# A change to a kernel

A Trainium2 kernel in raw Bass. Each change is traced through the code before it is run; then its result is given, and at the end why.

## The inputs

The reference program's inputs, by name, type and shape:

~~~text
L0_attn_x: float32 [4, 512, 256]
L0_attn_W_q: float32 [256, 256]
L0_attn_W_k: float32 [256, 256]
L0_attn_W_v: float32 [256, 256]
L0_attn_W_o: float32 [256, 256]
L0_ffn_Wr: float32 [256, 12]
L0_ffn_br: float32 [12]
L0_ffn_w1: float32 [12, 256, 640]
L0_ffn_b1: float32 [12, 640]
L0_ffn_w2: float32 [12, 640, 256]
L0_ffn_b2: float32 [12, 256]
L0_ffn_Wp1: float32 [256, 128]
L0_ffn_bp1: float32 [128]
L0_ffn_Wp2: float32 [128, 1]
L0_ffn_bp2: float32 [1]
L1_attn_kv_k: float32 [32, 128, 256]
L1_attn_kv_v: float32 [32, 128, 256]
L1_attn_Wq: float32 [256, 256]
L1_attn_Wo: float32 [256, 256]
L1_ffn_gate_w: float32 [8, 256]
L1_ffn_w_gate: float32 [8, 256, 176]
L1_ffn_w_up: float32 [8, 256, 176]
L1_ffn_w_down: float32 [8, 176, 256]
L1_ffn_shgate_w: float32 [256]
L1_ffn_shw_gate: float32 [256, 352]
L1_ffn_shw_up: float32 [256, 352]
L1_ffn_shw_down: float32 [352, 256]
~~~

## The kernel

This version passes the check below. Parts that the changes do not touch are left out, as marked.

~~~python
from contextlib import ExitStack
import concourse.bass as bass
from concourse import mybir
F32 = mybir.dt.float32
F32R = mybir.dt.float32r
BF16 = mybir.dt.bfloat16
F16 = mybir.dt.float16
U32 = mybir.dt.uint32
I32 = mybir.dt.int32
ACT = mybir.ActivationFunctionType
ALU = mybir.AluOpType
X = mybir.AxisListType.X
P = 128
D = 256
KD = D // P
NB = 4
S = 512
NT = NB * S // P
TB = S // P
# ... lines 20 to 24 left out
HEADS, DH = 16, 16
KEYS = 4096
NKT = KEYS // P
HG = 4
NG = HEADS // HG
PARTS = 3
QP = 2
SIDE = 3
HALF = 64
ROWS = SIDE * DH + QP
Q_PART = [0, 0, 1]
K_PART = [0, 1, 0]
NP = HG // 2
# ... lines 38 to 44 left out
def build(nc, a, out):
    with ExitStack() as ctx:
        arrivals = ctx.enter_context(ExitStack())
        def sb(name, shape, dt=F32, stack=ctx, side=None):
            return stack.enter_context(nc.sbuf_tensor(name, shape, dt, side=side))
        def sem(name):
            return ctx.enter_context(nc.semaphore(name))
        ps = ctx.enter_context(nc.psum_tensor("banks", [P, 8, 512], F32))
# ... lines 53 to 57 left out
        ident = sb("ident", [P, P])
        xn = sb("xn", [P, TB, D])
        xnT = sb("xnT", [P, KD, S])
        mhalf = sb("mhalf", [P, TB])
        acc = sb("acc", [P, NT, D])
# ... lines 63 to 68 left out
        wot = sb("wot", [P, KD, D])
# ... lines 70 to 101 left out
        def f32(t):
            return t.bitcast(F32)
# ... lines 104 to 130 left out
        def norm_pool(pool, n, L):
            pool.wait_ge(L.var_done, n + 1)
            nc.gpsimd.tensor_tensor(L.rstd[:], L.vareps[:], mhalf[:], ALU.pow).then_inc(L.rstd_done, 1)
# ... lines 134 to 146 left out
        main = Lane("", 0, xn, xnT, ctx)
# ... lines 148 to 180 left out
        with ExitStack() as l0:
# ... lines 182 to 250 left out
            with ExitStack() as at:
# ... lines 252 to 270 left out
                with nc.Fori(0, NB // 2) as b2i:
                    def rows_of(c):
                        return lambda t: x[:, bass.ds(2 * TB * b2i + TB * c + t, 1), :].rearrange("p o d -> p (o d)")
                    with nc.Block() as block:
# ... lines 275 to 293 left out
                        def _(pe):
# ... lines 295 to 300 left out
                            def qkv(L):
                                B = L.bank
# ... lines 303 to 400 left out
                        def _(dve):
# ... lines 402 to 411 left out
                            for L in lanes:
                                for i in range(TB):
                                    dve.wait_ge(L.score_mm, i + 1)
                                    nc.vector.tensor_reduce(L.nmax[:, i:i + 1], ps[:, L.bank + i, :], X, ALU.max,
                                                            negate=True).then_inc(L.nmax_done, 1)
# ... lines 417 to 421 left out
                            for c, L in enumerate(lanes):
                                rows = rows_of(c)
# ... lines 424 to 440 left out
            with ExitStack() as ex:
# ... lines 442 to 514 left out
                with nc.Block() as block:
# ... lines 516 to 570 left out
                    def _(pe):
                        pe.wait_ge(hits_ready, 1)
                        flat = hsum[:].rearrange("p t e -> p (t e)")
# ... lines 574 to 685 left out
                    def _(dve):
# ... lines 687 to 797 left out
                        for b in range(NBLK):
# ... lines 799 to 805 left out
                            if b in KEY_SPLIT:
                                n = KEY_SPLIT[b]
                                dve.wait_ge(keys_high, n + 1)
                                tt(ksp[n % 2][:, 1], kf[n % 2][:], f32(ksp[n % 2][:, 0]), ALU.subtract).then_inc(key_parts, 1)
# ... lines 810 to 822 left out
        xT1 = [xnT] + [sb(f"xT1_{b}", [P, KD, S]) for b in range(1, NB)]
# ... lines 824 to 833 left out
        def store_rows(sp, b, n):
            sp.wait_ge(main.norm_done, TB * (n + b + 1))
            sp.dma_start(normed.rearrange("(t p) d -> p t d", p=P)[:, TB * b:TB * (b + 1), :], xn[:]).then_inc(rows1_out, 16)
        with ExitStack() as l1:
            l1_used = []
            def l1_sems(names):
                made = [l1.enter_context(nc.semaphore(n)) for n in names.split()]
                l1_used.extend(made)
                return made
# ... lines 843 to 861 stand in the diff
                    row = r * HALF + SIDE * DH
                    sp.dma_start(f32(kst[i][row:row + QP]).rearrange("o h c -> o (h c)").rearrange("o (n c) -> o n c", c=P),
                                 ones[0:QP, :].unsqueeze(1).to_broadcast([QP, NP * KEYS // P, P])).then_inc(done, 16)
            def load_keys(sp, i, g, done, cols=slice(0, KEYS)):
                for r in range(2):
                    for s in range(SIDE):
                        src = kparts[K_PART[s]].rearrange("(q a r) c -> a r q c", a=2, r=DH)[r, :, g * NP:(g + 1) * NP, :]
                        sp.dma_start(f32(kst[i][r * HALF + s * DH:r * HALF + (s + 1) * DH, :, cols]), src[:, :, cols]).then_inc(done, 16)
            def load_values(sp, g, h):
                c = (g * HG + h) * DH
                sp.dma_start(vcur[g % 2][:, :, h, 0:DH], a["v"].rearrange("(t p) d -> p t d", p=P)[:, :, c:c + DH]
                             ).then_inc(v_loaded[g % 2], 16)
            def load_queries(sp, i, g):
                for r in range(2):
                    for s in range(SIDE):
# ... lines 877 to 888 stand in the diff
                for r in range(2):
                    rows = slice(r * HALF, r * HALF + SIDE * DH)
                    mm = nc.tensor.matmul(ps[:, base + r, :], qst[i][rows, hp, qt * P:(qt + 1) * P],
                                          keys[rows, hp, kb * 512:(kb + 1) * 512], start=True, stop=True)
# ... lines 893 to 904 stand in the diff
                def half_queries(m):
                    for k in range(KD):
# ... lines 907 to 909 left out
                def take_queries(act, b):
                    for m in range(KD):
# ... lines 912 to 914 left out
                        nc.scalar.copy(qsp[:, 0, m], ps[:, 2 + m, :]).then_inc(q_split, 1)
                        if b >= 2:
                            act.wait_ge(q_left, KD * (b - 1) + m + 1)
                        nc.scalar.copy(qf[:, m, :], ps[:, 2 + m, :]).then_inc(q_taken, 1)
                def leave(eng, ops, b, m):
                    eng.wait_ge(q_split, KD * b + m + 1)
                    eng.wait_ge(q_taken, KD * (b - 1) + m + 1)
                    ops.tensor_tensor(qsp[:, 1, m], qf[:, m], f32(qsp[:, 0, m]), ALU.subtract).then_inc(q_left, 1)
# ... lines 923 to 933 left out
                hp, gp, ephi, phi = (sb(n, [P, NB], F32, qs) for n in ("hp", "gp", "ephi", "phi"))
                phi_mm, ephi_done, fac_done, scaled = l1_sems("phi_mm ephi_done fac_done scaled")
                keys_in1, = l1_sems("keys_in1")
# ... lines 937 to 940 left out
                with nc.Block() as block:
                    @block.sync
                    def _(sp):
# ... lines 944 to 946 left out
                        for b in range(NB):
                            store_queries(sp, b)
                            if b == 1:
                                for h in range(HG):
                                    load_values(sp, 0, h)
                        sp.wait_ge(q_stored, 16 * KD * NB)
# ... lines 953 to 961 stand in the diff
                        for b in range(1, NB):
                            tiles = slice(TB * b, TB * (b + 1))
                            nc.gpsimd.tensor_scalar(acc[:, tiles, :], acc[:, tiles, :], fac[:, b:b + 1], None, ALU.mult).then_inc(scaled, 1)
                            pool.wait_ge(scaled, b)
                            nc.gpsimd.tensor_tensor(x[:, tiles, :], x[:, tiles, :], acc[:, tiles, :], ALU.add).then_inc(x_done, 1)
# ... lines 967 to 974 left out
                    def _(pe):
# ... lines 976 to 983 left out
                        pe.wait_ge(main.taken, KD)
                        half_queries(0)
                        half_queries(1)
                        pe.wait_ge(keys_in0, 16 * (2 * SIDE + 2))
                        pe.wait_ge(q_loaded[0], 16 * 2 * SIDE)
                        for u in range(NU):
                            if u in PIECE:
# ... lines 991 to 993 left out
                                else:
                                    if i == TB:
                                        pe.wait_ge(main.taken, KD * (b + 1))
# ... lines 997 to 1001 left out
                            if u >= 2:
                                pe.wait_ge(max_taken, u - 1)
                            if u == 4:
                                pe.wait_ge(keys_in1, 16 * 2 * SIDE)
                            max_unit(u, 0, kst[0], 4 + 2 * (u % 2)).then_inc(max_mm, 1)
# ... lines 1007 to 1015 left out
                    def _(dve):
# ... lines 1017 to 1043 left out
                        for m in range(KD):
# ... lines 1045 to 1047 left out
                            nc.vector.tensor_tensor(qsp[:, 1, m], ps[:, 2 + m, :], f32(qsp[:, 0, m]), ALU.subtract).then_inc(q_left, 1)
# ... lines 1049 to 1051 left out
                        for u in range(NU):
# ... lines 1053 to 1055 left out
                            if u in APPLY:
                                apply_of(APPLY[u])
                            dve.wait_ge(max_mm, u + 1)
# ... lines 1059 to 1070 stand in the diff
                for B in range(BATCHES - 1):
                    begin, end = B * NKT - (AHEAD if B else 0), (B + 1) * NKT - AHEAD
# ... lines 1073 to 1095 stand in the diff
            def score_bank(n):
                return n % 3 if n < LAST_SCORE else (n - LAST_SCORE) % WIDE
# ... lines 1098 to 1104 stand in the diff
            with nc.Block() as block:
                @block.sync
                def _(sp):
                    for B in range(BATCHES):
# ... lines 1109 to 1116 stand in the diff
                                sp.wait_ge(score_mm, NKT * HG * B)
                                load_queries(sp, NB - 1, g)
                            if g + 1 < NG:
                                if g == 0:
                                    load_ones(sp, 1, stage_in)
                                load_keys(sp, (g + 1) % 2, g + 1, stage_in)
                            else:
                                sp.dma_start(wgate[:], a["gateT"].rearrange("(k p) e -> p k e", p=P)).then_inc(gate_in, 16)
                                for k in range(KD):
                                    for h, w in enumerate(("wg", "wu")):
                                        sp.dma_start(wgu[:, k, :, h, :], a[w][k * P:(k + 1) * P, 0:E1 * H1].rearrange("p (e h) -> p e h", e=E1)
                                                     ).then_inc(late_in, 16)
                                        sp.dma_start(wsgu[:, k, h, :], a[w][k * P:(k + 1) * P, E1 * H1:E1 * H1 + HS1]).then_inc(late_in, 16)
                                sp.dma_start(wsd[:, 0:SC - 1, :], a["wd"][E1 * H1:E1 * H1 + (SC - 1) * P].rearrange("(c p) d -> p c d", p=P)
                                             ).then_inc(late_in, 16)
                                sp.dma_start(wsd[0:SR, SC - 1, :], a["wd"][E1 * H1 + (SC - 1) * P:E1 * H1 + HS1]).then_inc(late_in, 16)
                        if g + 1 < NG:
# ... lines 1134 to 1142 stand in the diff
                            load_queries(sp, i, g + 1)
                    for b in range(NB - 1):
                        store_rows(sp, b, NB)
                        sp.wait_ge(rows1_out, 16 * (b + 1))
                    sp.wait_ge(late_in, 16 * (4 * KD + 2))
# ... lines 1148 to 1158 stand in the diff
                    units = 0
                    def scores(B, kt, j):
                        g, i = divmod(B, NB)
                        n = (B * NKT + kt) * HG + j
                        if n >= LAST_SCORE + WIDE:
                            pe.wait_ge(exp_done, n - WIDE + 1)
                        elif n >= LAST_SCORE + 3:
                            wait_unit(pe, units - 2)
                            wait_unit(pe, units - 1)
                        elif n >= 3:
                            pe.wait_ge(exp_done, n - 2)
                        rows = slice((j % 2) * HALF, (j % 2) * HALF + ROWS)
                        nc.tensor.matmul(ps[:, score_bank(n), :], kst[g % 2][rows, j // 2, kt * P:(kt + 1) * P], qst[i][rows, j // 2, :],
                                         start=True, stop=True).then_inc(score_mm, 1)
                    def values(G, half):
                        B, kt = divmod(G, NKT)
                        g = B // NB
                        cols = slice(half * S // 2, (half + 1) * S // 2)
                        if half == 0:
                            if kt == 0 and B % NB == 0:
                                pe.wait_ge(v_loaded[g % 2], 16 * HG * (g // 2 + 1))
                            pe.wait_ge(exp_done, HG * (G + 1))
                            if kt == 0 and B:
                                pe.wait_ge(sums_taken, B)
                        for j in range(HG):
                            mm = nc.tensor.matmul(ps[32 * j:32 * j + VC, 7, cols], vcur[g % 2][:, kt, j, :],
                                                  pring[:, (G % 2) * HG + j, cols], start=(kt == 0 and half == 0),
                                                  stop=(kt == NKT - 1 and half == 1), skip_group_check=True)
# ... lines 1187 to 1208 stand in the diff
                                mm = router(bank, b, t)
                        return mm
                    def unit(kind, i, u):
                        nonlocal units
                        base = unit_bank(units)
                        if units >= 2:
                            wait_unit(pe, units - 2)
                        if units >= LAST_UNIT:
                            wait_unit(pe, units - 1)
                        if kind == "max":
                            g = i // NB
                            if u == 0:
                                pe.wait_ge(q_loaded[i % NB], 16 * 2 * SIDE * (g + 1))
                                if i % NB == 0:
                                    pe.wait_ge(stage_in, 16 * (2 * SIDE * g + 2))
# ... lines 1224 to 1236 stand in the diff
                        unit(*e)
                    for G in range(BATCHES * NKT):
                        B, kt = divmod(G, NKT)
                        if kt == 0:
                            pe.wait_ge(rows_in, 16 * 2 * QP * (B + 1))
# ... lines 1242 to 1248 left out
                        scores(B, kt, 2)
                        scores(B, kt, 3)
                        for e in two:
                            unit(*e)
                        if G:
# ... lines 1254 to 1284 stand in the diff
                            act.wait_ge(score_mm, n + 1)
                            if G >= 2 and j == 0:
# ... lines 1287 to 1295 stand in the diff
                    ch = Chain(dve, steps[0])
                    units = 0
# ... lines 1298 to 1367 stand in the diff
                return sb(name, shape, dt, l3)
            def l3_sems(names):
                return [l3.enter_context(nc.semaphore(n)) for n in names.split()]
            (z, ez, zmax, zsum, zrec, probs, top, topi, topf, dtop, etop, tsum, trec, wtop, hit, whit) = choice_buffers(l3, NT, "_1")
            ezs, sgate = s3("ezs", [P, NT]), s3("sgate", [P, NT])
# ... lines 1373 to 1389 left out
            owner_i = s3("owner1_i", [P, NBLK1], I32)
            slot_hot = s3("slot1_hot", [P, PAIRS1, P], F16)
            block_hot = s3("block1_hot", [P, PAIRS1, NBLK1], F16)
            block_both = s3("block1_both", [P, PAIRS1, 2, NBLK1], F16)
            listed = s3("listed1", [P, 2, NBLK1])
# ... lines 1395 to 1401 stand in the diff
            up = [s3(f"up{i}", [P, HS1]) for i in range(2)]
            hs = [s3(f"hs{i}", [P, HS1]) for i in range(2)]
            hT = [s3(f"hT1_{i}", [P, SC, P]) for i in range(2)]
            yo = [s3(f"yo1_{i}", [P, D]) for i in range(YO)]
            yb = [s3(f"yb{b}", [P, TOP1, TB, D]) for b in range(NB)]
            consts_set, wd_in, f_mm, f_taken, z_ready, ez_ready, hits_ready, rank_mm, hot_ready, list_mm = l3_sems(
# ... lines 1408 to 1414 left out
            yb_in = l3_sems(" ".join(f"yb_in{b}" for b in range(NB)))
            stored = sem("stored")
            NU1 = NT + NBLK1
# ... lines 1418 to 1427 stand in the diff
            def wait_h(eng, n):
                if n <= ON_POOL:
                    eng.wait_ge(h_pool, n)
                else:
                    eng.wait_ge(h_dve, n - ON_POOL)
            def wait_hT(eng, n):
                if n <= NT:
                    eng.wait_ge(hT_act, n)
                else:
                    eng.wait_ge(hT_dve, n - NT)
            with nc.Block() as block:
                @block.sync
                def _(sp):
                    for c in range(2):
                        sp.dma_start(wd[:, :, c, :], a["wd"][0:E1 * H1].rearrange("(e c r) d -> c r e d", e=E1, c=2)[c]).then_inc(wd_in, 16)
                    sp.wait_ge(main.norm_done, TB)
                    sp.dma_start(normed.rearrange("(t p) d -> p t d", p=P)[:, TB * LB:TB * NB, :], xn[:]).then_inc(rows1_out, 16)
                    for s in range(YO):
                        sp.wait_ge(y_out[s], 16 * len(range(s, NBLK1, YO)))
                    for b in range(NB):
                        for k in range(TOP1):
                            r0 = k * NB * S + b * S
                            sp.dma_start(yb[b][:, k], placed[r0:r0 + S].rearrange("(t p) d -> p t d", p=P)).then_inc(yb_in[b], 16)
# ... lines 1451 to 1456 left out
                def _(pool):
                    nc.gpsimd.iota(upto_i[:], pattern=[[1, P]], base=0, channel_multiplier=0).then_inc(consts_set, 1)
                    nc.gpsimd.iota(token_i[:], pattern=[[P, NT]], base=1, channel_multiplier=1).then_inc(consts_set, 1)
                    nc.gpsimd.iota(fill_i[:], pattern=[[P, NT]], base=0, channel_multiplier=0).then_inc(consts_set, 1)
                    nc.gpsimd.iota(spare_i[:], pattern=[[P, NBLK1]], base=TOP1 * NB * S + 1, channel_multiplier=1).then_inc(consts_set, 1)
                    def multiply(u):
# ... lines 1463 to 1466 left out
                        nc.gpsimd.tensor_tensor(hs[u % 2][:], sg[u % 2][:], up[u % 2][:], ALU.mult).then_inc(h_pool, 1)
# ... lines 1468 to 1498 left out
                def _(pe):
                    experts = {}
                    def load_owners(b):
# ... lines 1502 to 1504 left out
                        _, values = nc.values_load_multi_w_load_instructions(
                            owner_i[0:1, b:b + n], engines=[mybir.EngineType.PE], min_val=0, max_val=E1 - 1,
                            skip_runtime_bounds_check_because="a count from 0 that the vector engine has clamped to the last expert")
                        for i, v in enumerate(values):
                            experts[b + i] = v
                    LOADED = 4
                    def front_step(n):
# ... lines 1512 to 1528 stand in the diff
                        mm.then_inc(f_mm, 1)
# ... lines 1530 to 1536 stand in the diff
                    def lists(k):
                        pe.wait_ge(hot_ready, k + 1)
                        for i in range(NT):
                            n = k * NT + i
                            mm = nc.tensor.matmul(ps[:, FB, 0:2 * NBLK1], slot_hot[:, n, :], block_both[:, n].rearrange("p r b -> p (r b)"),
# ... lines 1542 to 1544 left out
                    def gate_up(u):
                        if u >= 2:
                            wait_h(pe, u - 1)
                        bank = 2 * (u % 2)
# ... lines 1549 to 1555 stand in the diff
                                                          start=(k == 0), stop=(k == KD - 1))
                                mm.then_inc(g_mm, 1)
# ... lines 1558 to 1625 left out
                def _(act):
                    def gate(u):
                        bank = 2 * (u % 2)
                        if u < NT:
# ... lines 1630 to 1634 left out
                            nc.scalar.copy(up[u % 2][:], ps[:, bank + 1, 0:HS1]).then_inc(up_taken, 1)
# ... lines 1636 to 1639 left out
                    def result(u):
                        act.wait_ge(y_mm, u + 1)
                        if u < NT:
                            if u == TB * LB:
                                act.wait_ge(f_taken, 2)
                            nc.scalar.copy(acc[:, u, :], ps[:, 5 + u % 2, 0:D]).then_inc(y_taken, 1)
                        else:
# ... lines 1647 to 1649 left out
                            nc.scalar.copy(yo[b % YO][:], ps[:, 5 + u % 2, 0:D]).then_inc(y_taken, 1)
                    def take_hT(u):
# ... lines 1652 to 1655 left out
                        nc.scalar.copy(hT[u % 2][0:SR, SC - 1, :], ps[0:SR, 4, (SC - 1) * P:SC * P]).then_inc(hT_act, 1)
# ... lines 1657 to 1668 left out
                    result(NU1 - 1)
                @block.vector
# ... lines 1671 to 1687 stand in the diff
                                nc.vector.tensor_copy(upto[:], upto_i[:])
                                nc.vector.tensor_copy(token[:], token_i[:])
                                nc.vector.tensor_copy(fill[:], fill_i[:])
# ... lines 1691 to 1697 stand in the diff
                    tt(z[:, :, 0:E1], z1[:], spread(zmax, NT, E1), ALU.subtract).then_inc(z_ready, 1)
                    choose_top(dve, ch, NT, E1, ez_ready)
# ... lines 1700 to 1849 left out
~~~

## The check

Each version is built for the chip and then run in the instruction-level simulator with its race detector on. The run must end, and the outputs must be finite and agree with the reference within bounds. A version can fail by a data race, a semaphore race, a deadlock, NaN or inf, wrong values, a read of memory that it has not written, or a refusal by the build. The simulator fills memory that was never written with NaN and refuses most reads of bytes that still belong to an earlier tile.

## Change 1, to the kernel above

~~~diff
--- before.py
+++ after.py
@@ -843,19 +843,20 @@
             kst = [sb(f"kst{i}", [P, NP, KEYS], F32R, l1) for i in range(2)]
             qst = [sb(f"qst{i}", [P, NP, S], F32R, l1) for i in range(NB)]
             vcur = [sb(f"vcur{i}", [P, NKT, HG, VC], F32, l1) for i in range(2)]
-            aT = vcur[NG % 2][:].rearrange("p t h c -> p (t h c)")[:, 0:KD * S].rearrange("p (k s) -> p k s", k=KD)
             pring = sb("pring", [P, 2 * HG, S], F32, l1)
             osb = sb("osb", [P, S], F32, l1)
-            turned = xn[:, 0:S // D, :].rearrange("p t d -> p (t d)")
+            bc = sb("bc", [P, S], F32, l1)
             orec = sb("orec", [P, TB, HG], F32, l1)
-            maxp = sb("maxp", [P, 2, 2, NP, TB, KEYS // 512], F32, l1)
+            maxp = sb("maxp", [P, 2, NP, TB, KEYS // 512], F32, l1)
             mneg = sb("mneg", [P, HG * TB], F32, l1)
-            mres = sb("mres", [HG * TB, P], F32, l1)
-            mrow = sb("mrow", [HG * TB, QP, P], F32R, l1)
+            mparts = sb("mparts", [P, QP, HG * TB], F32R, l1)
+            mrows = sb("mrows", [P, QP * HG * TB], F32, l1)
+            maxima = nc.dram_tensor("maxima", [P, QP * HG * TB], F32).ap()
             q_loaded = l1_sems(" ".join(f"q_loaded{i}" for i in range(NB)))
             v_loaded = l1_sems("v_loaded0 v_loaded1")
-            keys_in0, max_mm, max_taken, max_turned = l1_sems("keys_in0 max_mm max_taken max_turned")
-            rows_in, max_done, rows_ready = l1_sems("rows_in max_done rows_ready")
+            keys_in0, max_mm, max_taken = l1_sems("keys_in0 max_mm max_taken")
+            rows_out, rows_in, max_done, high_done, low_done, rows_ready = l1_sems(
+                "rows_out rows_in max_done high_done low_done rows_ready")
             q_mm, q_taken, q_split, q_left, q_stored, x_done = l1_sems("q_mm q_taken q_split q_left q_stored x_done")
             def load_ones(sp, i, done):
                 for r in range(2):
@@ -877,12 +878,16 @@
                         src = qparts[Q_PART[s]].rearrange("(q a r) c -> a r q c", a=2, r=DH)[r, :, g * NP:(g + 1) * NP,
                                                                                             i * S:(i + 1) * S]
                         sp.dma_start(f32(qst[i][r * HALF + s * DH:r * HALF + (s + 1) * DH]), src).then_inc(q_loaded[i], 16)
-            def load_maxima(sp, i):
+            def store_maxima(sp, B):
+                sp.wait_ge(rows_ready, B + 1)
+                sp.dma_start(maxima, mrows[:]).then_inc(rows_out, 16)
+            def load_maxima(sp, B):
+                sp.wait_ge(rows_out, 16 * (B + 1))
                 for r in range(2):
                     for s in range(QP):
-                        row = r * HALF + SIDE * DH + s
-                        sp.dma_start(f32(qst[i][row:row + 1]).rearrange("o h s -> o (h s)"),
-                                     f32(mrow[r * NP * TB:(r + 1) * NP * TB, s, :])).then_inc(rows_in, 16)
+                        row, n = r * HALF + SIDE * DH + s, (s * 2 + r) * NP * TB
+                        sp.dma_start(f32(qst[B % NB][row:row + 1]).rearrange("o h (t q j) -> o (h t) q j", t=TB, q=4),
+                                     maxima.rearrange("(q n) j -> n q j", q=4)[n:n + NP * TB]).then_inc(rows_in, 16)
             NU = TB * (KEYS // 512) * (HG // 2)
             def max_unit(u, i, keys, base):
                 qt, kb, hp = u // 16, (u % 16) // 2, u % 2
@@ -893,12 +898,21 @@
                 return mm
             def max_reduce(u, B, base):
                 qt, kb, hp = u // 16, (u % 16) // 2, u % 2
-                return nc.vector.tensor_reduce(maxp[:, B % 2, :, hp, qt, kb], ps[:, base:base + 2, :], X, ALU.max)
+                return nc.vector.tensor_reduce(maxp[:, :, hp, qt, kb], ps[:, base:base + 2, :], X, ALU.max)
             steps = [0]
-            def out_rows(g, i):
-                return acc[:, TB * i:TB * (i + 1), g * HG * DH:(g + 1) * HG * DH].rearrange("p t (h d) -> p t h d", h=HG)
             def max_total(B):
-                return nc.vector.tensor_reduce(mneg[:], maxp[:, B % 2].rearrange("p r h t k -> p (r h t) k"), X, ALU.max, negate=True)
+                return nc.vector.tensor_reduce(mneg[:], maxp[:].rearrange("p r h t k -> p (r h t) k"), X, ALU.max, negate=True)
+            def max_high(dve, B):
+                dve.wait_ge(max_done, B + 1)
+                nc.vector.tensor_copy(mparts[:, 0, :], mneg[:]).then_inc(high_done, 1)
+            def max_low(dve, B):
+                dve.wait_ge(high_done, B + 1)
+                nc.vector.tensor_tensor(mparts[:, 1, :], mneg[:], f32(mparts[:, 0, :]), ALU.subtract).then_inc(low_done, 1)
+            def max_turned(dve, B):
+                dve.wait_ge(low_done, B + 1)
+                if B:
+                    dve.wait_ge(rows_out, 16 * B)
+                nc.vector.transpose(mrows[:], f32(mparts[:]).rearrange("p s n -> p (s n)")).then_inc(rows_ready, 1)
             with ExitStack() as qs:
                 qf = sb("qf", [P, KD, S], F32, qs)
                 qsp = sb("qsp", [P, QP, KD, S], F32R, qs)
@@ -953,9 +967,12 @@
                         for b in range(1, NB - 1):
                             sp.wait_ge(q_loaded[b], 16 * 2 * SIDE)
                         sp.wait_ge(v_loaded[0], 16 * HG)
+                        store_maxima(sp, 0)
+                        load_maxima(sp, 0)
                     @block.gpsimd
                     def _(pool):
                         norm_pool(pool, 0, main)
+                        nc.gpsimd.memset(bc[:], 1.0)
                         for i in range(2):
                             nc.gpsimd.memset(vcur[i][:, :, :, DH], 1.0)
                         pool.wait_ge(fac_done, 1)
@@ -1059,12 +1076,16 @@
                             max_reduce(u, 0, 4 + 2 * (u % 2)).then_inc(max_taken, 1)
                         dve.wait_ge(max_taken, NU)
                         max_total(0).then_inc(max_done, 1)
+                        max_high(dve, 0)
+                        max_low(dve, 0)
+                        max_turned(dve, 0)
                         steps[0] = ch.n
             wgu = sb("wgu", [P, KD, E1, 2, H1], F32, arrivals, "right")
             wsgu = sb("wsgu", [P, KD, 2, HS1], F32, arrivals, "right")
             wsd = sb("wsd", [P, SC, D], F32, arrivals, "right")
-            FRONTS = [[0, 1, 3, 4, 7, 8, 10], [5, 6, 9, 11, 14, 15, 17], [13, 16, 18, 19, 22, 23, 26]]
-            AHEAD = 3
+            aT = acc[:].rearrange("p t d -> p (t d)").rearrange("p (b k s) -> p b k s", b=NB, k=KD)
+            FRONTS = [[0, 1, 5, 6, 8], [4, 7, 12, 13, 15], [11, 14, 19, 20, 23]]
+            AHEAD = 6
             BATCHES = NG * NB
             def schedule():
                 plan = [[] for _ in range(BATCHES * NKT)]
@@ -1073,23 +1094,16 @@
                     done = 0 if B else EARLY
                     for u in range(done, NU):
                         plan[begin + (u - done) * (end - begin) // (NU - done)].append(("max", B + 1, u))
-                for B in range(BATCHES - 1):
-                    plan[(B + 1) * NKT - AHEAD].append(("turn_max", B + 1, 0))
-                    plan[(B + 1) * NKT + 2].append(("turn_out", B, 0))
                 for b, kts in enumerate(FRONTS):
                     for n, kt in enumerate(kts):
                         plan[(BATCHES - 1) * NKT + kt].append(("front", b, n))
                 return plan
-            EARLY = 5
+            EARLY = 8
             plan = schedule()
-            first = [("turn_max", 0, 0)] + [("max", 1, u) for u in range(EARLY)]
-            tail = ("turn_out", BATCHES - 1, 0)
-            flat = first + [e for ev in plan for e in ev] + [tail]
-            by_act = [e[0] in ("turn_max", "turn_out") and e is not tail for e in flat]
-            nth_taken = [by_act[:n + 1].count(by_act[n]) for n in range(len(flat))]
-            stage_in, score_mm, exp_done, value_mm, sums_taken, unit_mm, unit_taken, unit_act, mrow_act, outs_ready, out_done, late_in = \
-                l1_sems("stage_in score_mm exp_done value_mm sums_taken unit_mm unit_taken unit_act mrow_act outs_ready "
-                                  "out_done late_in")
+            first = [("max", 1, u) for u in range(EARLY)]
+            tail = [("turn_out", BATCHES - 1, 0), ("turn_back", BATCHES - 1, 0)]
+            stage_in, score_mm, exp_done, value_mm, sums_taken, unit_mm, unit_taken, spread_in, rec_done, out_done, packed, late_in = \
+                l1_sems("stage_in score_mm exp_done value_mm sums_taken unit_mm unit_taken spread_in rec_done out_done packed late_in")
             LAST_SCORE = (BATCHES - 1) * NKT * HG
             LAST_UNIT = len(first) + sum(len(ev) for ev in plan[:(BATCHES - 1) * NKT])
             WIDE = 5
@@ -1098,7 +1112,18 @@
             def unit_bank(n):
                 return 3 + 2 * (n % 2) if n < LAST_UNIT else WIDE
             def wait_unit(eng, n):
-                eng.wait_ge(unit_act if by_act[n] else unit_taken, nth_taken[n])
+                eng.wait_ge(unit_taken, n + 1)
+            def spread_sums(sp, B):
+                sp.wait_ge(sums_taken, B + 1)
+                for j in range(HG):
+                    sp.dma_start(bc[32 * j:32 * j + DH, :], osb[32 * j + DH:32 * j + DH + 1, :].unsqueeze(1).to_broadcast([1, DH, S])
+                                 ).then_inc(spread_in, 16)
+            def pack(sp, B):
+                g, i = divmod(B, NB)
+                sp.wait_ge(out_done, B + 1)
+                for j in range(HG):
+                    row = (g % 2) * HG * DH + j * DH
+                    sp.dma_start(aT[row:row + DH, i, g // 2, :], osb[32 * j:32 * j + DH, :]).then_inc(packed, 16)
             def halves(G):
                 ev = plan[G]
                 return ev[:(len(ev) + 1) // 2], ev[(len(ev) + 1) // 2:]
@@ -1109,8 +1134,6 @@
                         g, i = divmod(B, NB)
                         if i == 0:
                             if g == 0:
-                                sp.wait_ge(rows_ready, 1)
-                                load_maxima(sp, 0)
                                 sp.wait_ge(rows_in, 16 * 2 * QP)
                                 load_queries(sp, NB - 1, 0)
                             if g:
@@ -1134,9 +1157,12 @@
                             if g and i == 0:
                                 sp.wait_ge(value_mm, NKT * B)
                             load_values(sp, g + 1, i)
+                        if B:
+                            spread_sums(sp, B - 1)
+                            pack(sp, B - 1)
                         if B + 1 < BATCHES:
-                            sp.wait_ge(rows_ready, B + 2)
-                            load_maxima(sp, (B + 1) % NB)
+                            store_maxima(sp, B + 1)
+                            load_maxima(sp, B + 1)
                             sp.wait_ge(rows_in, 16 * 2 * QP * (B + 2))
                         if g + 1 < NG and i < NB - 1:
                             sp.wait_ge(score_mm, NKT * HG * (B + 1))
@@ -1148,11 +1174,11 @@
                 @block.gpsimd
                 def _(pool):
                     for B in range(BATCHES - 1):
-                        pool.wait_ge(outs_ready, B + 1)
-                        g, i = divmod(B, NB)
-                        nc.gpsimd.tensor_tensor(out_rows(g, i), turned.rearrange("p (t h c) -> p t h c", t=TB, h=HG)[:, :, :, 0:DH],
-                                                orec[:].unsqueeze(3).to_broadcast([P, TB, HG, DH]), ALU.mult).then_inc(out_done, 1)
-                    for b in range(NB - 1):
+                        if B == BATCHES - 2:
+                            norm_pool(pool, NB, main)
+                        pool.wait_ge(rec_done, B + 1)
+                        nc.gpsimd.tensor_tensor(osb[:], osb[:], bc[:], ALU.mult).then_inc(out_done, 1)
+                    for b in range(1, NB - 1):
                         norm_pool(pool, NB + b, main)
                 @block.tensor
                 def _(pe):
@@ -1187,22 +1213,19 @@
                         if half:
                             mm.then_inc(value_mm, 1)
                     def front_products(pe, b, n, bank):
-                        if n in (2, 4, 6):
+                        if n in (2, 4):
                             wait_unit(pe, units - 1)
                         if n in (0, 1):
                             if n == 0:
-                                pe.wait_ge(out_done, BATCHES - NB + b + 1)
-                            for t in range(TB):
-                                mm = nc.tensor.transpose(ps[:, bank, t * P:(t + 1) * P], acc[:, TB * b + t, n * P:(n + 1) * P], ident[:])
+                                pe.wait_ge(packed, 16 * HG * (BATCHES - NB + b + 1))
+                            for t in range(2 * n, 2 * n + 2):
+                                for k in range(KD):
+                                    mm = nc.tensor.matmul(ps[:, bank, (t % 2) * D:(t % 2 + 1) * D], aT[:, b, k, t * P:(t + 1) * P],
+                                                          wot[:, k, :], start=(k == 0), stop=(k == KD - 1))
                         elif n in (2, 3):
-                            for t in range(2 * (n - 2), 2 * (n - 2) + 2):
-                                for k in range(KD):
-                                    mm = nc.tensor.matmul(ps[:, bank, (t % 2) * D:(t % 2 + 1) * D], aT[:, k, t * P:(t + 1) * P],
-                                                          wot[:, k, :], start=(k == 0), stop=(k == KD - 1))
-                        elif n in (4, 5):
                             pe.wait_ge(main.norm_done, TB * (NB + b + 1))
                             for t in range(TB):
-                                mm = nc.tensor.transpose(ps[:, bank, t * P:(t + 1) * P], xn[:, t, (n - 4) * P:(n - 3) * P], ident[:])
+                                mm = nc.tensor.transpose(ps[:, bank, t * P:(t + 1) * P], xn[:, t, (n - 2) * P:(n - 1) * P], ident[:])
                         else:
                             pe.wait_ge(gate_in, 16)
                             for t in range(TB):
@@ -1224,13 +1247,13 @@
                             mm = max_unit(u, i % NB, kst[g % 2], base)
                         elif kind == "front":
                             mm = front_products(pe, i, u, base)
-                        elif kind == "turn_max":
-                            pe.wait_ge(max_done, i + 1)
-                            mm = nc.tensor.transpose(ps[0:HG * TB, base, 0:P], mneg[:], ident[:])
-                        else:
+                        elif kind == "turn_out":
                             pe.wait_ge(sums_taken, i + 1)
                             for t in range(TB):
                                 mm = nc.tensor.transpose(ps[:, base, t * P:(t + 1) * P], osb[:, t * P:(t + 1) * P], ident[:])
+                        else:
+                            for t in range(TB):
+                                mm = nc.tensor.transpose(ps[:, base, t * P:(t + 1) * P], bc[:, t * P:(t + 1) * P], ident[:])
                         mm.then_inc(unit_mm, 1)
                         units += 1
                     for e in first:
@@ -1254,31 +1277,16 @@
                             values(G - 1, 1)
                     values(BATCHES * NKT - 1, 0)
                     values(BATCHES * NKT - 1, 1)
-                    unit(*tail)
+                    for e in tail:
+                        unit(*e)
                 @block.scalar
                 def _(act):
-                    units = 0
-                    def take_units(events):
-                        nonlocal units
-                        for kind, i, u in events:
-                            base = unit_bank(units)
-                            if kind == "turn_max":
-                                act.wait_ge(unit_mm, units + 1)
-                                if i:
-                                    act.wait_ge(rows_in, 16 * 2 * QP * i)
-                                nc.scalar.copy(mrow[:, 0, :], ps[0:HG * TB, base, 0:P]).then_inc(mrow_act, 1)
-                                nc.scalar.copy(mres[:], ps[0:HG * TB, base, 0:P]).then_inc(unit_act, 1)
-                            elif kind == "turn_out":
-                                act.wait_ge(unit_mm, units + 1)
-                                if i:
-                                    act.wait_ge(out_done, i)
-                                nc.scalar.copy(turned, ps[:, base, :]).then_inc(unit_act, 1)
-                            units += 1
-                    take_units(first)
                     for G in range(BATCHES * NKT):
                         B, kt = divmod(G, NKT)
                         if B and kt == 1:
                             act.wait_ge(value_mm, NKT * B)
+                            if B > 1:
+                                act.wait_ge(packed, 16 * HG * (B - 1))
                             nc.scalar.copy(osb[:], ps[:, 7, :]).then_inc(sums_taken, 1)
                         for j in range(HG):
                             n = G * HG + j
@@ -1287,9 +1295,8 @@
                                 act.wait_ge(value_mm, G - 1)
                             nc.scalar.activation(pring[:, n % (2 * HG), :], ps[:, score_bank(n), :], ACT.Exp,
                                                  scale=float(DH) ** -0.5).then_inc(exp_done, 1)
-                            if j % 2:
-                                take_units(halves(G)[j // 2])
                     act.wait_ge(value_mm, NKT * BATCHES)
+                    act.wait_ge(packed, 16 * HG * (BATCHES - 1))
                     nc.scalar.copy(osb[:], ps[:, 7, :]).then_inc(sums_taken, 1)
                 @block.vector
                 def _(dve):
@@ -1298,70 +1305,66 @@
                     def unit(kind, i, u):
                         nonlocal units
                         base = unit_bank(units)
-                        if not by_act[units]:
-                            dve.wait_ge(unit_mm, units + 1)
+                        dve.wait_ge(unit_mm, units + 1)
                         if kind == "max":
                             max_reduce(u, i, base).then_inc(unit_taken, 1)
                             if u == NU - 1:
                                 wait_unit(dve, units)
                                 max_total(i).then_inc(max_done, 1)
+                                max_high(dve, i)
                         elif kind == "front":
                             front_results(i, u, base)
-                        elif kind == "turn_out" and i == BATCHES - 1:
+                        elif kind == "turn_out":
                             view = ps[:, base, :].rearrange("p (t h c) -> p t h c", t=TB, h=HG)
-                            dve.wait_ge(out_done, BATCHES - 1)
                             ch(nc.vector.reciprocal(orec[:], view[:, :, :, DH]))
                             ch.wait()
-                            dst = out_rows(NG - 1, NB - 1)
+                            dst = bc[:].rearrange("p (t q h d) -> p t q h d", t=TB, q=2, h=HG)[:, :, (NG - 1) % 2]
                             for t in range(TB):
                                 w = nc.vector.tensor_tensor(dst[:, t], view[:, t, :, 0:DH],
                                                             orec[:, t, :].unsqueeze(2).to_broadcast([P, HG, DH]), ALU.mult)
                             w.then_inc(unit_taken, 1)
+                        else:
+                            rows = slice((NG - 1) % 2 * HG * DH, (NG - 1) % 2 * HG * DH + HG * DH)
+                            nc.vector.tensor_copy(aT[rows, NB - 1, (NG - 1) // 2, :], ps[rows, base, :]).then_inc(unit_taken, 1)
                         units += 1
-                    def rest_of_maxima(B):
-                        dve.wait_ge(unit_act, nth_taken[flat.index(("turn_max", B, 0))])
-                        dve.wait_ge(mrow_act, B + 1)
-                        nc.vector.tensor_tensor(mrow[:, 1, :], mres[:], f32(mrow[:, 0, :]), ALU.subtract).then_inc(rows_ready, 1)
-                    def sums_back(B):
-                        dve.wait_ge(unit_act, nth_taken[flat.index(("turn_out", B, 0))])
-                        nc.vector.reciprocal(orec[:], turned.rearrange("p (t h c) -> p t h c", t=TB, h=HG)[:, :, :, DH]
-                                             ).then_inc(outs_ready, 1)
+                    def reciprocals(B):
+                        dve.wait_ge(spread_in, 16 * HG * (B + 1))
+                        nc.vector.reciprocal(bc[:], bc[:]).then_inc(rec_done, 1)
                     def front_results(b, n, bank):
                         rows = lambda t: x[:, TB * b + t, :]
-                        if n in (0, 1, 4, 5):
-                            dst = aT if n < 2 else xT1[b]
-                            nc.vector.tensor_copy(dst[:, n % 2, :], ps[:, bank, :]).then_inc(unit_taken, 1)
-                        elif n in (2, 3):
-                            t = TB * b + 2 * (n - 2)
+                        if n in (2, 3):
+                            nc.vector.tensor_copy(xT1[b][:, n % 2, :], ps[:, bank, :]).then_inc(unit_taken, 1)
+                        elif n in (0, 1):
+                            t = TB * b + 2 * n
                             nc.vector.tensor_tensor(x[:, t:t + 2, :].rearrange("p t d -> p (t d)"),
                                                     x[:, t:t + 2, :].rearrange("p t d -> p (t d)"), ps[:, bank, :],
                                                     ALU.add).then_inc(unit_taken, 1)
-                            if n == 3:
+                            if n == 1:
                                 wait_unit(dve, units)
                                 norm_stats(dve, NB + b, rows, main)
                                 dve.wait_ge(main.rstd_done, NB + b + 1)
                                 if b:
                                     dve.wait_ge(rows1_out, 16 * b)
-                                else:
-                                    dve.wait_ge(out_done, BATCHES - 1)
                                 for t in range(TB):
                                     nc.vector.tensor_scalar(xn[:, t, :], rows(t), main.meanvar[:, t, 0:1], main.rstd[:, t:t + 1],
                                                             ALU.subtract, ALU.mult).then_inc(main.norm_done, 1)
                         else:
                             take_logits(ch, bank, b, unit_taken)
-                    for n, e in enumerate(first):
-                        if n == 2:
-                            rest_of_maxima(0)
+                    RECIPROCAL = 14
+                    for e in first:
                         unit(*e)
                     for G in range(BATCHES * NKT):
                         B, kt = divmod(G, NKT)
-                        if B and kt == 4:
-                            sums_back(B - 1)
-                        if B + 1 < BATCHES and kt == NKT - AHEAD + 1:
-                            rest_of_maxima(B + 1)
+                        if B and kt == (RECIPROCAL if B < BATCHES - 1 else 5):
+                            reciprocals(B - 1)
                         for e in plan[G]:
                             unit(*e)
-                    unit(*tail)
+                        if B + 1 < BATCHES and kt == NKT - AHEAD:
+                            max_low(dve, B + 1)
+                        if B + 1 < BATCHES and kt == NKT - AHEAD + 1:
+                            max_turned(dve, B + 1)
+                    for e in tail:
+                        unit(*e)
             clear(step, *main.norm_sems, *l1_used)
         with ExitStack() as l3:
             def s3(name, shape, dt=F32):
@@ -1395,7 +1398,6 @@
             source, target, absent = (s3(n, [P, NBLK1]) for n in ("source1", "target1", "absent1"))
             source_i, target_i = (s3(n, [P, NBLK1], I32) for n in ("source1_i", "target1_i"))
             XG, YO = 8, 3
-            aT = s3("aT", [P, KD, S])
             xg = [s3(f"xg1_{i}", [P, D]) for i in range(XG)]
             xgT = [s3(f"xgT1_{i}", [P, KD, P]) for i in range(2)]
             sg = [s3(f"sg{i}", [P, HS1]) for i in range(2)]
@@ -1418,10 +1420,10 @@
             FB = 7
             LB = NB - 1
             routed = lambda u: u - NT
-            EXP_STEP = 5
-            F_STEPS = {(0, 0): 0, (0, 1): 1, (1, 0): 2, (1, 1): 3, (3, 0): 4, (3, 1): 5, (4, 0): 6}
-            RANK_STEP = (8, 0)
-            LIST_STEPS = {(10, 0): 0, (11, 0): 1}
+            EXP_STEP = 4
+            F_STEPS = {(0, 0): 0, (0, 1): 1, (2, 0): 2, (2, 1): 3, (3, 0): 4}
+            RANK_STEP = (7, 0)
+            LIST_STEPS = {(9, 0): 0, (10, 0): 1}
             rows3 = lambda t: x[:, TB * LB + t, :]
             widths = [(c, min(P, HS1 - c * P)) for c in range(SC)]
             ON_POOL = NT - 2
@@ -1512,17 +1514,14 @@
                         if n:
                             pe.wait_ge(f_taken, n)
                         if n in (0, 1):
-                            for t in range(TB):
-                                mm = nc.tensor.transpose(ps[:, FB, t * P:(t + 1) * P], acc[:, TB * LB + t, n * P:(n + 1) * P], ident[:])
+                            for t in range(2 * n, 2 * n + 2):
+                                for k in range(KD):
+                                    mm = nc.tensor.matmul(ps[:, FB, (t % 2) * D:(t % 2 + 1) * D], aT[:, LB, k, t * P:(t + 1) * P],
+                                                          wot[:, k, :], start=(k == 0), stop=(k == KD - 1))
                         elif n in (2, 3):
-                            for t in range(2 * (n - 2), 2 * (n - 2) + 2):
-                                for k in range(KD):
-                                    mm = nc.tensor.matmul(ps[:, FB, (t % 2) * D:(t % 2 + 1) * D], aT[:, k, t * P:(t + 1) * P],
-                                                          wot[:, k, :], start=(k == 0), stop=(k == KD - 1))
-                        elif n in (4, 5):
                             pe.wait_ge(main.norm_done, TB)
                             for t in range(TB):
-                                mm = nc.tensor.transpose(ps[:, FB, t * P:(t + 1) * P], xn[:, t, (n - 4) * P:(n - 3) * P], ident[:])
+                                mm = nc.tensor.transpose(ps[:, FB, t * P:(t + 1) * P], xn[:, t, (n - 2) * P:(n - 1) * P], ident[:])
                         else:
                             for t in range(TB):
                                 mm = router(FB, LB, t)
@@ -1530,7 +1529,7 @@
                     def ranks():
                         pe.wait_ge(hits_ready, 1)
                         pe.wait_ge(consts_set, 8)
-                        pe.wait_ge(f_taken, 7)
+                        pe.wait_ge(f_taken, 5)
                         flat = hsum[:].rearrange("p t e -> p (t e)")
                         nc.tensor.matmul(ps[:, FB, 0:NT * E1], earlier[:], flat, start=True, stop=True)
                         nc.tensor.matmul(ps[:, FB, NT * E1:2 * NT * E1], ones[:], flat, start=True, stop=True).then_inc(rank_mm, 1)
@@ -1549,7 +1548,7 @@
                         if u < NT:
                             b, i = divmod(u, TB)
                             if b == LB:
-                                pe.wait_ge(f_taken, 6)
+                                pe.wait_ge(f_taken, 4)
                             for h in range(2):
                                 for k in range(KD):
                                     mm = nc.tensor.matmul(ps[:, bank + h, 0:HS1], xT1[b][:, k, i * P:(i + 1) * P], wsgu[:, k, h, :],
@@ -1671,17 +1670,16 @@
                 def _(dve):
                     ch = Chain(dve)
                     tt = nc.vector.tensor_tensor
-                    for n in range(7):
+                    for n in range(5):
                         dve.wait_ge(f_mm, n + 1)
-                        if n in (0, 1, 4, 5):
-                            dst = aT if n < 2 else xT1[LB]
-                            nc.vector.tensor_copy(dst[:, n % 2, :], ps[:, FB, :]).then_inc(f_taken, 1)
-                        elif n in (2, 3):
-                            t = TB * LB + 2 * (n - 2)
+                        if n in (2, 3):
+                            nc.vector.tensor_copy(xT1[LB][:, n % 2, :], ps[:, FB, :]).then_inc(f_taken, 1)
+                        elif n in (0, 1):
+                            t = TB * LB + 2 * n
                             tt(x[:, t:t + 2, :].rearrange("p t d -> p (t d)"), x[:, t:t + 2, :].rearrange("p t d -> p (t d)"),
                                ps[:, FB, :], ALU.add).then_inc(f_taken, 1)
-                            if n == 3:
-                                dve.wait_ge(f_taken, 4)
+                            if n == 1:
+                                dve.wait_ge(f_taken, 2)
                                 norm_stats(dve, 0, rows3, main)
                                 norm_apply(dve, 0, rows3, main)
                                 dve.wait_ge(consts_set, 4)
@@ -1691,7 +1689,7 @@
                                 nc.vector.tensor_copy(spare[:], spare_i[:])
                         else:
                             take_logits(ch, FB, LB, f_taken)
-                    dve.wait_ge(f_taken, 7)
+                    dve.wait_ge(f_taken, 5)
                     ch.wait()
                     ch(nc.vector.tensor_reduce(zmax[:], z1[:], X, ALU.max))
                     ch.wait()
~~~

### Trace

**Step 1. The hunks.**
- Buffers: the `aT` view of `vcur`, the `turned` view of `xn`, `mres` and `mrow` go. `bc`, `mparts`, `mrows` and DRAM `maxima` come. `maxp` loses its double buffer.
- Semaphores: `max_turned`, `unit_act`, `mrow_act`, `outs_ready` go. `rows_out`, `high_done`, `low_done`, `spread_in`, `rec_done`, `packed` come.
- Helpers: `store_maxima`, `load_maxima` through DRAM; `max_high`, `max_low`, `max_turned` on the vector engine.
- First block: SP stores and loads batch 0 maxima; Pool sets `bc` to 1.0.
- Schedule: `FRONTS` has 5 steps, `AHEAD` is 6, `EARLY` is 8, `aT` is a view of `acc`; all units are taken on the vector engine.
- Attention block: SP spreads sums and packs outputs; Pool multiplies `osb` by `bc`; the tail has two units.
- Last stage: five front steps instead of seven, with shifted step constants.

**Step 2. Maxima layout.** `mparts` holds QP*HG*TB = 2*4*4 = 32 columns, so `transpose` acts on [128, 32]. The Trainium skill's VectorE page says this transpose works on 32×32 blocks. Hence `mrows[32q+n, j]` is column n of token 32q+j. The load uses `maxima.rearrange("(q n) j -> n q j", q=4)[n:n+8]` with n = (s*2+r)*8; `max_total` flattens `(r h t)`, so eight rows are (h, t) of that r. The destination is `(h t) q j` with strides 128, 32, 1, and h stride 512 equals 4*128. Each side has 8*4*32 = 1024 elements. The mapping agrees.

**Step 3. Maxima ordering.** Is `maxp` overwritten early? For batch 1, units 8 to 63 occupy slots (u-8)*26//56, the last at 25. `wait_unit(dve, units)`, then `max_total`, then `max_high` waits `max_done`. The next reduction into `maxp` follows that wait. `max_low` comes at kt 26 and waits `high_done`; `max_turned` at kt 27 waits `low_done` and, for B, `rows_out` 16*B, the previous store's completion. `mrows` is therefore free. Could the next `max_high` overwrite `mparts` under the transpose? Tensor work in the next batch follows `rows_in`, which follows `rows_ready`, so its units are ordered after it.

Could a store of `maxima` overtake the previous load? SP waits `rows_in` 64 before batch 1's store, and 64*(B+2) after each later load. No overlap remains.

**Step 4. Is there a cycle at a batch boundary?** PE waits `rows_in` 64*(B+1) at kt 0. For B+1 that needs kt 27 of B on the vector engine, whose units at kt 26 and 27 are max units for B+2. Their queries: `qst[0..2]` of the next group load after their batch in the present group, more than one batch earlier; `qst[3]` loads at the group start, while its units begin at kt 26 of the group's second batch. `AHEAD` 6 closes without a cycle.

**Step 5. Sums and outputs.** Batch 0: Act copies bank 7 at B=1, kt 1, so `sums_taken` is 1. SP spreads four DMAs, so `spread_in` is 64; the vector engine at kt 14 waits 64 and inverts `bc`; Pool waits `rec_done` 1, multiplies, `out_done` 1; SP packs, `packed` 64. At B=2, Act waits `packed` 64 before rewriting `osb`. A middle trip, B=9, waits 512 = eight batches (0 to 7) packed. At B=15 it waits 896, covering batch 13. Each wait is for the total issued so far, because the following pack needs a later `sums_taken`. No different increments can satisfy it.

Is `bc` rewritten while Pool reads it? Spread of B follows `sums_taken` B+1, which follows pack B-1, which follows `out_done` B. It is not.

**Step 6. Unwritten bytes in `bc` or `osb`?** The spread writes partitions 32j to 32j+15 only. `memset(bc[:], 1.0)` in the earlier block fills the rest, and reciprocals keep them 1. `osb` is written over all partitions by the copy of `ps[:, 7, :]`; bank 7's history is in left-out lines, but the replaced code made the same copy of `ps[:, 7, :]`. The spread takes the single row 32j+DH, where `vcur[..., DH]` ones give the sums.

**Step 7. `aT` in `acc`.** Pool's last read of `acc` lies in the preceding block. Row (g%2)*64+j*16 with k = g//2 is channel g*64+j*16+d. In the last stage Act writes tile 12 onward over `aT[:, 3]` only after `act.wait_ge(f_taken, 2)`, which covers both product steps. The reads close there.

**Step 8. Last batch.** Front 0 at kt 0 needs `packed` 832: batch 12, done in batch 13. Pool at B=14 first runs `norm_pool(pool, NB, main)`; its variance comes at kt 1, before the kt 5 reciprocals. SP then packs batch 14 (`packed` 960) and goes on to `store_rows`, so the vector engine's `rows1_out` wait at kt 7 is met. Front 2 at kt 11 needs 960, also met; Pool's norms 5 and 6 match kt 7 and 14. The removed `out_done` wait guarded `turned` in `xn`, which no longer exists.

**Step 9. Tail.** `turn_out` on PE waits `sums_taken` 16, which follows `packed` 960 and so `out_done` 15; the vector engine may thus write `bc`. `turn_back` waits the previous unit through `units >= LAST_UNIT`. `bc` splits as t4 × q2 × h4 × d16 = 512; q=1 gives rows 64 to 127, copied to `aT[64:128, 3, 1]`. The other half holds old finite values and is not copied. Every unit increments `unit_taken` once, so `n + 1` is right; `take_logits` is left out but receives `unit_taken`.

**Step 10. Last stage.** Counts 7, 6, 4 become 5, 4, 2 consistently. `F_STEPS` ends at (3, 0), `EXP_STEP` is 4, and later steps move by one too. Where Pool calls its norm there is left out.

**Step 11. Space and operands.** The l1 buffers grow by 2048+128+128-512-512-1024 = 256 bytes per partition; the total cannot be formed. Pool touches SBUF only, DMA touches SBUF and DRAM, and vector writes to PSUM are absent. The broadcast DMA repeats its source, which the Trainium skill's DMA page allows.

**Step 12. Weighing.** No fault was followed to failure. The riskiest new access is Pool's in-place product on `osb` beside the spread and pack DMAs; it is closed by `act.wait_ge(packed, 16 * HG * (B - 1))`, `pool.wait_ge(rec_done, B + 1)` and, ahead of the pack, `sp.wait_ge(out_done, B + 1)`. The remaining doubt is the unseen last-stage order. The forecast is a pass.

Verdict before the run: it passes the check (chance of passing: 80 in 100).

### Result

The version passed the check. It also gave the right result on a Trainium2 chip.

## Why change 1 passed

A near version deadlocked:

~~~text
DeadlockException: Deadlock detected!
simulate(): machine quiescent with 23 timeline(s) still parked — deadlock:
  core 0 I-10089: parked on SemWait { wait: SyncWait { sync_type: semaphore, id: 249, ant_name: Some("out_done"), wait_mode: sem_ge_imm, wait_value: Some(15), wait_reg: None }, receive_overhead_ns: 0 }
  core 0 I-10134: parked on SemWait { wait: SyncWait { sync_type: semaphore, id: 248, ant_name: Some("rec_done"), wait_mode: sem_ge_imm, wait_value: Some(15), wait_reg: None }, receive_overhead_ns: 35 }
[cut]
~~~

From that version to this one:

~~~diff
--- before.py
+++ after.py
@@ -1175,7 +1175,9 @@
                 def _(pool):
                     for B in range(BATCHES - 1):
+                        if B == BATCHES - 2:
+                            norm_pool(pool, NB, main)
                         pool.wait_ge(rec_done, B + 1)
                         nc.gpsimd.tensor_tensor(osb[:], osb[:], bc[:], ALU.mult).then_inc(out_done, 1)
-                    for b in range(NB - 1):
+                    for b in range(1, NB - 1):
                         norm_pool(pool, NB + b, main)
                 @block.tensor
~~~

The near version broke at the order of two Pool jobs in batch 15. `FRONTS[0]` puts front step n=1 at kt 1. There the vector engine runs `norm_stats` and then `dve.wait_ge(main.rstd_done, NB + b + 1)`, value 5. It reaches `reciprocals(14)`, which raises `rec_done` to 15, only at kt 5.

The printed Pool line `if B == BATCHES - 2: norm_pool(pool, NB, main)` puts norm 4 ahead of `pool.wait_ge(rec_done, B + 1)` at B=14. Norm 4 needs only the variance from kt 1, so the vector engine goes on.

In the near version norm 4 stood after the loop. Pool waited for `rec_done` 15 while the vector engine needed norm 4 to get there. The message shows `rec_done` 15 parked, likely this Pool wait, and `out_done` 15, likely SP's `pack` of batch 14. The vector wait is not shown in the cut list.

The kernel before the change kept norms after the loop safely: `sums_back(B - 1)` at kt 4 preceded the front steps of kt 4, where n=3 stood, so `outs_ready` 15 came first.

The rule comes from the code and message: an engine's waits stand in its program order.

The trace in hindsight. The forecast was right. Step 8 decided it: it ran Pool's B=14 trip, put norm 4's variance at kt 1 and the reciprocals at kt 5, and followed `rows1_out` to its store. Its numbers recount: 832, 960, kt 7 and kt 14.



Step 12 named the `osb` product as the riskiest access, not the norm order that step 8 had closed. Step 6 rested bank 7's unwritten rows partly on left-out lines and on the replaced code; step 10 left the last stage's Pool norm open. The simulator's pass settles both there, and the chip gave the right result.

To carry over. When a change moves a step that one engine waits on ahead of the step that frees its partner, put both engines' programs side by side for the last trip and check that the partner's work comes first in its own order.
